# A change to a kernel

A Trainium2 kernel in raw Bass. Each change is traced through the code before it is run; then its result is given, and at the end why.

## The inputs

From the reference program:

~~~python
kernel_name = 'mk_flamingo_gated_d1_seqx_r8_b3ad37'
~~~

The reference program's inputs, by name, type and shape:

~~~text
x: float32 [4, 256, 256]
ctx_1024: float32 [4, 256, 128]
g_xattn: float32 [1]
g_ffn: float32 [1]
L0_xattn_in_proj_w: float32 [256, 128]
L0_xattn_conv_w: float32 [256, 4]
L0_xattn_conv_b: float32 [256]
L0_xattn_x_proj_w: float32 [40, 256]
L0_xattn_dt_proj_w: float32 [256, 8]
L0_xattn_dt_proj_b: float32 [256]
L0_xattn_A_log: float32 [256, 16]
L0_xattn_D: float32 [256]
L0_ffn_gate_w: float32 [8, 256]
L0_ffn_shared_wg: float32 [352, 256]
L0_ffn_shared_wu: float32 [352, 256]
L0_ffn_shared_wd: float32 [256, 352]
L0_ffn_exp_wg: float32 [8, 176, 256]
L0_ffn_exp_wu: float32 [8, 176, 256]
L0_ffn_exp_wd: float32 [8, 256, 176]
~~~

## The kernel

This version passes the check below. Parts that the changes do not touch are left out, as marked.

~~~python
from contextlib import ExitStack
import numpy as np
import concourse.bass as bass
from concourse import mybir
F32 = mybir.dt.float32
BF16 = mybir.dt.bfloat16
U32 = mybir.dt.uint32
ALU = mybir.AluOpType
ACT = mybir.ActivationFunctionType
P = 128
B, L, D = 4, 256, 256
DM, DI, DS, DC, DR = 128, 256, 16, 4, 8
EH = DI // P
LH = L // P
KT = D // P
NE, FF = 8, 176
NU = NE + 2
FCAT = NU * FF
FB = (FCAT + P - 1) // P
LASTF = FCAT - (FB - 1) * P
SCALE = 2.5
EPS = 1e-5
# ... lines 23 to 26 left out
PC_ALOG = PC_D + EH
PC_GX = PC_ALOG + EH * DS
PC_GF = PC_GX + 1
PC_IOTA = PC_GF + 1
NPC = PC_IOTA + NE
# ... lines 32 to 86 stand in the diff
def mixer(nc, ctxT, x, params, w_in, w_x, w_dt, w_gate, w_up, w_down, ident_in, sel_in, out):
    order = schedule()
    with ExitStack() as stack:
        def sb(name, shape, dt=F32):
            return stack.enter_context(nc.sbuf_tensor(name, shape, dt))
        def ps(name, shape, dt=F32):
            return stack.enter_context(nc.psum_tensor(name, shape, dt))
        def sem(name):
            return stack.enter_context(nc.semaphore(name))
        ctx_sb = sb("ctx_sb", [P, B, L])
        x_sb = sb("x_sb", [P, B, LH, D])
        par = sb("par", [P, NPC])
# ... lines 99 to 101 left out
        wg = sb("wg", [P, KT, NE])
        wup = sb("wup", [P, KT, NU, 2 * FF])
        wdn = sb("wdn", [P, FB, D])
        ident = sb("ident", [P, P])
        sel = sb("sel", [P, 2 * DS, P], BF16)
        cwh = sb("cwh", [P, EH * DC + EH])
        aneg = sb("aneg", [P, EH * DS])
        aexp = sb("aexp", [P, EH * DS])
        gtanh = sb("gtanh", [P, 2])
        gates = sb("gates", [P, 2])
        minus_half = sb("minus_half", [P, B * LH])
        zst = sb("zst", [P, B * LH, 6])
        zmv = sb("zmv", [P, B * LH, 2])
        zve = sb("zve", [P, B * LH])
        zrs = sb("zrs", [P, B * LH])
        zn = sb("zn", [P, LH, L])
        zt = sb("zt", [P, LH, L])
        sz = sb("sz", [P, 2, LH, L])
# ... lines 120 to 124 left out
        parts = sb("parts", [XROWS, 2, L], BF16)
# ... lines 126 to 130 left out
        drel = sb("drel", [P, EH, L])
        dy = sb("dy", [P, EH, L])
        dnc = sb("dnc", [P, EH, L])
        dsum = sb("dsum", [P, EH, L])
        delta = sb("delta", [P, 2, EH, L])
# ... lines 136 to 146 stand in the diff
        mv2 = sb("mv2", [P, LH, 2])
        ve2 = sb("ve2", [P, LH])
        rs2 = sb("rs2", [P, LH])
        hn = sb("hn", [P, LH, D])
        hnT = sb("hnT", [P, 2, KT, L])
        rex = sb("rex", [P, LH * NE])
        rs1 = sb("rs1", [P, LH * NE])
        score = sb("score", [P, LH * NE])
        top = sb("top", [P, LH, 8])
        topi = sb("topi", [P, LH, 8], U32)
        topf = sb("topf", [P, LH, 2])
        den = sb("den", [P, LH])
        rden = sb("rden", [P, LH])
        topw = sb("topw", [P, LH, 2])
        pick = sb("pick", [P, LH, 2, NE])
        wtok = sb("wtok", [P, 2, LH, NE])
        tg = sb("tg", [P, 2, FF])
        ag = sb("ag", [P, 2, FF])
        hcat = sb("hcat", [P, 2, FCAT])
# ... lines 166 to 172 stand in the diff
        psD = ps("psD", [P, 2, D])
        d_par, d_ctx0, d_ctx, d_win, d_wx = sem("d_par"), sem("d_ctx0"), sem("d_ctx"), sem("d_win"), sem("d_wx")
        d_wdt, d_id, d_sel, d_x0, d_x = sem("d_wdt"), sem("d_id"), sem("d_sel"), sem("d_x0"), sem("d_x")
        d_wg, d_wup, d_wdn = sem("d_wg"), sem("d_wup"), sem("d_wdn")
# ... lines 177 to 183 stand in the diff
        s_xdbl, s_xd, s_hi, s_rest, s_parts = sem("s_xdbl"), sem("s_xd"), sem("s_hi"), sem("s_rest"), sem("s_parts")
# ... lines 185 to 191 stand in the diff
                                                       sem("s_rex"), sem("s_rt"), sem("s_w"))
        s_up, s_tanh, s_ag, s_mul, s_tr, s_ht, s_dn, s_fin = (sem("s_up"), sem("s_tanh"), sem("s_ag"), sem("s_mul"),
# ... lines 194 to 207 stand in the diff
                return []
            t, j = divmod(u0, NU)
            return [NG * t + g for g in range(NG) if group_last_unit(g) == j]
        block = stack.enter_context(nc.Block())
        @block.sync
        def _(sp):
            sp.dma_start(ctx_sb[:, 0, :], ctxT[:, 0, :]).then_inc(d_ctx0, 16)
            sp.dma_start(wx[:, :, :], w_x).then_inc(d_wx, 16)
            sp.dma_start(sel[0:XROWS, :, :], sel_in).then_inc(d_sel, 16)
            sp.dma_start(x_sb[:, 0], x[0].rearrange("(h p) d -> p h d", p=P)).then_inc(d_x0, 16)
            sp.dma_start(ctx_sb[:, 1:B, :], ctxT[:, 1:B, :]).then_inc(d_ctx, 16)
            for b in range(1, B):
                sp.dma_start(x_sb[:, b], x[b].rearrange("(h p) d -> p h d", p=P)).then_inc(d_x, 16)
            sp.dma_start(wg[:, :, :], w_gate).then_inc(d_wg, 16)
            for k in range(KT):
# ... lines 223 to 225 left out
            for task, i in order:
# ... lines 227 to 229 left out
                elif task == "dt" and i >= 1:
# ... lines 231 to 233 left out
                    sp.dma_start(bb[:, i % 2], brows[i].unsqueeze(0).broadcast_to([P, DS, L])).then_inc(d_bb, 16)
                elif task in ("gate", "flush"):
                    for unit in ([i] if task == "gate" else range(UNITS, UNITS + 4)):
                        for g in groups_after(unit, 4):
                            t, q = divmod(g, NG)
                            if q == NG - 1:
                                b, h = divmod(t, LH)
                                sp.wait_ge(s_fin, t + 1)
                                sp.dma_start(out[b, h * P:(h + 1) * P, :], outb[:, t % 2, :]).then_inc(d_out[t % 2], 16)
            for q in d_out:
                sp.wait_ge(q, 16 * B * LH // 2)
        @block.tensor
        def _(pe):
            psM_read = []
            def take_misc(reader, value):
                if psM_read:
                    pe.wait_ge(*psM_read.pop())
                psM_read.append((reader, value))
            def spread_b(k):
                b = 2 * k // DS
                take_misc(s_bb, k + 1)
                pe.wait_ge(s_parts, b + 1)
                for i in range(2):
                    last = pe.matmul(psM[:, i * L:(i + 1) * L], sel[0:XROWS, (2 * k + i) % DS, :], parts[:, b % 2, :],
                                     start=True, stop=True)
                last.then_inc(s_bps, 1)
            for task, i in order:
                if task == "project":
# ... lines 262 to 267 left out
                    for h in range(EH):
                        last = pe.matmul(psM[:, h * L:(h + 1) * L], win[:, h * P:(h + 1) * P], ctx_sb[:, i, :],
                                         start=True, stop=True)
                    last.then_inc(s_xin, 1)
                elif task == "xproj":
# ... lines 273 to 276 left out
                    for h in range(EH):
                        last = pe.matmul(psM[0:XM, 0:L], wx[:, h, :], u[:, i % 2, h, :], start=(h == 0), stop=(h == EH - 1))
                    last.then_inc(s_xdbl, 1)
                elif task == "dt":
# ... lines 281 to 284 left out
                    for h in range(EH):
                        last = pe.matmul(psM[:, h * L:(h + 1) * L], wdt[XROWS:XM, h * P:(h + 1) * P],
                                         xdbl[XROWS:XM, :], start=True, stop=True)
                    last.then_inc(s_dtp, 1)
                elif task == "spread_b":
                    if i == 0:
# ... lines 291 to 324 stand in the diff
                elif task == "logits":
                    take_misc(s_rex, i + 1)
# ... lines 327 to 335 stand in the diff
                    for unit in ([i] if task == "up" else range(UNITS, UNITS + 4)):
                        if unit < UNITS:
                            t, j = divmod(unit, NU)
# ... lines 339 to 345 stand in the diff
                                last = pe.matmul(psU[:, unit % 2, 0:2 * FF], hnT[:, b % 2, k, lh * P:(lh + 1) * P],
                                                 wup[:, k, j, :], start=(k == 0), stop=(k == KT - 1))
                            last.then_inc(s_up, 1)
                        for g in groups_after(unit, 2):
                            t, q = divmod(g, NG)
                            take_misc(s_ht, g + 1)
                            pe.wait_ge(s_mul, unit - 1)
                            for f in range(*GROUPS[q]):
                                m = P if f < FB - 1 else LASTF
                                c = (f - GROUPS[q][0]) * P
                                last = pe.transpose(psM[0:m, c:c + P], hcat[:, t % 2, f * P:f * P + m], ident[:, :])
                            last.then_inc(s_tr, 1)
                        for g in groups_after(unit, 3):
                            t, q = divmod(g, NG)
# ... lines 360 to 363 left out
                            if q == 0 and t == 0:
                                pe.wait_ge(s_ys, 1)
                            pe.wait_ge(s_ht, g + 1)
                            for f in range(*GROUPS[q]):
                                m = P if f < FB - 1 else LASTF
                                c = (f - GROUPS[q][0]) * P
                                last = pe.matmul(psD[:, 0, :], hT[0:m, g % HT_RING, c:c + P], wdn[0:m, f, :],
                                                 start=(f == 0), stop=(f == FB - 1))
                            last.then_inc(s_dn, 1)
        @block.scalar
        def _(act):
            act.dma_start(par[:, :], params).then_inc(d_par, 16)
            act.dma_start(win[:, :], w_in).then_inc(d_win, 16)
# ... lines 377 to 393 stand in the diff
                act.copy(bb[:, 0, 2 * k:2 * k + 2, :].rearrange("p s l -> p (s l)"), psM[:, :]).then_inc(s_bb, 1)
            for task, i in order:
                if task == "load":
                    act.wait_ge(d_par, 16)
                    act.activation(gtanh[:, :], par[:, PC_GX:PC_GX + 2], ACT.Tanh).then_inc(s_gt, 1)
                    act.activation(aexp[:, :], par[:, PC_ALOG:PC_ALOG + EH * DS], ACT.Exp).then_inc(s_aexp, 1)
                elif task == "project_out":
# ... lines 401 to 405 left out
                    for h in range(EH):
                        act.activation(xh[:, i % 2, h, :], psM[:, h * L:(h + 1) * L], ACT.Identity,
                                       scale=Wh[:, h, DC - 1:DC],
# ... lines 409 to 411 left out
                    act.copy(xraw[:, :, :].rearrange("p h l -> p (h l)"), psM[:, :]).then_inc(s_xh, 1)
# ... lines 413 to 417 left out
                elif task == "xproj_out":
# ... lines 419 to 424 left out
                    act.copy(xdbl[0:XM, :], psM[0:XM, 0:L]).then_inc(s_xd, 1)
                    if i >= 2:
                        act.wait_ge(s_cps, DS * (i - 1))
# ... lines 428 to 430 left out
                    act.copy(parts[:, i % 2, :], xdbl[0:XROWS, :]).then_inc(s_hi, 1)
                elif task == "dt_out":
# ... lines 433 to 435 left out
                    for h in range(EH):
                        act.activation(dabs[:, h, :], psM[:, h * L:(h + 1) * L], ACT.Abs,
                                       bias=par[:, PC_DTB + h:PC_DTB + h + 1]).then_inc(s_soft, 1)
                    for h in range(EH):
                        last = act.activation(drel[:, h, :], psM[:, h * L:(h + 1) * L], ACT.Relu,
                                              bias=par[:, PC_DTB + h:PC_DTB + h + 1])
                        last.then_inc(s_soft, 1)
                elif task == "softplus":
                    act.preload_act_table_set("natural_log_exp_and_others")
                    act.wait_ge(s_soft, 6 * i + 2)
                    act.activation(dexp[:, :, :], dabs[:, :, :], ACT.Exp, scale=-1.0).then_inc(s_soft, 1)
                    act.wait_ge(s_soft, 6 * i + 5)
# ... lines 448 to 454 stand in the diff
                elif task == "spread_b":
                    copy_b(i)
                elif task == "first":
                    exps(0)
                elif task == "scan":
                    if i + 1 < B * DS:
                        exps(i + 1)
                elif task == "z_gate":
                    act.wait_ge(s_zn, LH * (i + 1))
                    if i >= 1:
# ... lines 465 to 479 stand in the diff
                            act.wait_ge(s_up, unit + 1)
                            if unit >= 2:
                                act.wait_ge(s_ag, unit - 1)
                            act.activation(tg[:, unit % 2, :], psU[:, unit % 2, 0:FF], ACT.Tanh,
                                           scale=0.5).then_inc(s_tanh, 1)
                        for g in groups_after(unit, 2):
# ... lines 486 to 489 left out
                            full = sum(1 for f in range(*GROUPS[q]) if f < FB - 1) * P
                            last = act.copy(hT[:, g % HT_RING, 0:full], psM[:, 0:full])
                            if q == NG - 1:
                                last = act.copy(hT[0:LASTF, g % HT_RING, full:full + P], psM[0:LASTF, full:full + P])
                            last.then_inc(s_ht, 1)
        @block.vector
        def _(dve):
            links = [0]
            def link(ins):
                links[0] += 1
                ins.then_inc(s_chain, 1)
                dve.wait_ge(s_chain, links[0])
# ... lines 502 to 507 stand in the diff
                dst = hcat[:, t % 2, j * FF:(j + 1) * FF]
                up = psU[:, unit % 2, FF:2 * FF]
                if j < 2:
# ... lines 511 to 523 stand in the diff
                    dve.wait_ge(s_gt, 1)
                    dve.tensor_scalar(gates[:, :], gtanh[:, :], 0.5, None, ALU.mult).then_inc(s_gates, 1)
                    dve.wait_ge(s_aexp, 1)
                    dve.tensor_scalar(aneg[:, :], aexp[:, :], -1.0, None, ALU.mult).then_inc(s_aneg, 1)
                elif task in ("tap0", "tap1", "tap2"):
# ... lines 529 to 533 left out
                    for h in range(EH):
                        if k >= 1:
                            dve.wait_ge(s_tap, EH * ((DC - 1) * i + k - 1) + h + 1)
                        dve.scalar_tensor_tensor(xh[:, i % 2, h, back:L], xraw[:, h, 0:L - back],
                                                 Wh[:, h, k:k + 1], xh[:, i % 2, h, back:L],
                                                 ALU.mult, ALU.add).then_inc(s_tap, 1)
                elif task == "silu_u":
                    dve.wait_ge(s_tu, i + 1)
                    if i >= 2:
                        dve.wait_ge(s_uD, EH * (i - 1))
                    dve.scalar_tensor_tensor(u[:, i % 2], tu[:, :, :], 1.0, xh[:, i % 2], ALU.add,
                                             ALU.mult).then_inc(s_u, 1)
                elif task == "split":
                    dve.wait_ge(s_hi, i + 1)
                    m1, m2 = 2 * 2 * DS, 2 * DS
                    dve.tensor_tensor(rest1[:, :], xdbl[0:m1, :], parts[0:m1, i % 2, :], ALU.subtract).then_inc(s_rest, 1)
                    dve.wait_ge(s_rest, i + 1)
                    link(dve.tensor_copy(parts[0:m1, i % 2, :], rest1[:, :]))
                    link(dve.tensor_tensor(rest2[:, :], rest1[0:m2, :], parts[0:m2, i % 2, :], ALU.subtract))
                    dve.tensor_copy(parts[0:m2, i % 2, :], rest2[:, :]).then_inc(s_parts, 1)
                elif task == "delta":
                    dve.wait_ge(s_soft, 6 * i + 5)
                    link(dve.tensor_scalar(dy[:, :, :], dexp[:, :, :], 1.0, None, ALU.add))
                    link(dve.scalar_tensor_tensor(dnc[:, :, :], dy[:, :, :], -1.0, dexp[:, :, :], ALU.add, ALU.subtract))
                    link(dve.tensor_tensor(dsum[:, :, :], drel[:, :, :], dnc[:, :, :], ALU.subtract))
                    dve.wait_ge(s_soft, 6 * i + 6)
                    if i >= 2:
                        dve.wait_ge(s_dA, DS * (i - 1))
                        dve.wait_ge(s_dbu, DS * (i - 1))
                    dve.tensor_tensor(delta[:, i % 2], dln[:, :, :], dsum[:, :, :], ALU.add).then_inc(s_delta, 1)
# ... lines 564 to 583 stand in the diff
                    if i == 1:
                        dve.wait_ge(d_x, 16 * (B - 1))
                    for h in range(LH):
                        dve.bn_stats(zst[:, i * LH + h, :], x_sb[:, i, h, :]).then_inc(s_zst, 1)
                    dve.wait_ge(s_zst, LH * (i + 1))
                    for h in range(LH):
                        dve.bn_aggr(zmv[:, i * LH + h, :], zst[:, i * LH + h, :]).then_inc(s_zmv, 1)
                elif task == "z_norm":
# ... lines 592 to 595 left out
                    for h in range(LH):
                        c = i * LH + h
                        dve.tensor_scalar(zn[:, h, :], x_sb[:, i, h, :], zmv[:, c, 0:1], zrs[:, c:c + 1],
                                          ALU.subtract, ALU.mult).then_inc(s_zn, 1)
                elif task == "z_gate":
                    dve.wait_ge(s_zt, i + 1)
# ... lines 602 to 663 stand in the diff
                    for unit in ([i] if task == "gate" else range(UNITS, UNITS + 4)):
                        if unit < UNITS:
                            dve.wait_ge(s_tanh, unit + 1)
                            dve.scalar_tensor_tensor(ag[:, unit % 2, :], tg[:, unit % 2, :], 1.0,
                                                     psU[:, unit % 2, 0:FF], ALU.add, ALU.mult).then_inc(s_ag, 1)
                        for g in groups_after(unit, 4):
                            t, q = divmod(g, NG)
                            if q == NG - 1:
                                b, lh = divmod(t, LH)
                                dve.wait_ge(s_dn, g + 1)
                                if t >= 2:
                                    dve.wait_ge(d_out[t % 2], 16 * (t // 2))
                                dve.scalar_tensor_tensor(outb[:, t % 2, :], psD[:, 0, :], gates[:, 1:2],
                                                         x2[:, b, lh, :], ALU.mult, ALU.add).then_inc(s_fin, 1)
# ... lines 678 to 712 stand in the diff
                        pool.wait_ge(s_mh, 1)
                    c = slice(i * LH, (i + 1) * LH)
                    pool.tensor_scalar(zve[:, c], zmv[:, c, 1], EPS, None, ALU.add).then_inc(s_zve, 1)
# ... lines 716 to 727 stand in the diff
    from concourse.bass_utils import run_bass_kernel_spmd
    a = {k: np.asarray(v) for k, v in inputs.items()}
    def halves(w):
        return w.reshape(w.shape[0], -1, P).transpose(2, 1, 0)
    def channels(w):
        return w.reshape(EH, P, -1).transpose(1, 0, 2).reshape(P, -1)
    params = np.concatenate([
        channels(a["L0_xattn_conv_w"]), channels(a["L0_xattn_conv_b"]), channels(a["L0_xattn_dt_proj_b"]),
        channels(a["L0_xattn_D"]), channels(a["L0_xattn_A_log"]),
        np.broadcast_to(a["g_xattn"].reshape(1, 1), (P, 1)), np.broadcast_to(a["g_ffn"].reshape(1, 1), (P, 1)),
        np.broadcast_to(np.arange(NE, dtype=np.float32), (P, NE))], axis=1)
# ... lines 739 to 742 left out
    rows = np.arange(XROWS) % (2 * DS)
    arrays = {
# ... lines 745 to 751 left out
        "w_up": both.reshape(NU, 2 * FF, KT, P).transpose(3, 2, 0, 1),
        "w_down": np.concatenate([a["L0_ffn_shared_wd"].T, a["L0_ffn_exp_wd"].transpose(0, 2, 1).reshape(NE * FF, D)]),
        "ident": np.eye(P, dtype=np.float32),
        "sel": np.broadcast_to((rows[:, None] == np.arange(2 * DS))[:, :, None], (XROWS, 2 * DS, P)).astype(ml_dtypes.bfloat16),
# ... lines 756 to 758 left out
    args = [nc.dram_tensor(k, v.shape, mybir.dt.from_np(v.dtype), kind="ExternalInput").ap() for k, v in arrays.items()]
    out = nc.dram_tensor("out_0", (B, L, D), F32, kind="ExternalOutput").ap()
    mixer(nc, *args, out)
    return run_bass_kernel_spmd(nc, [arrays], core_ids=[0]).results[0]["out_0"]
~~~

## The check

Each version is built for the chip and then run in the instruction-level simulator with its race detector on. The run must end, and the outputs must be finite and agree with the reference within bounds. A version can fail by a data race, a semaphore race, a deadlock, NaN or inf, wrong values, a read of memory that it has not written, or a refusal by the build. The simulator fills memory that was never written with NaN and refuses most reads of bytes that still belong to an earlier tile.

## Change 1, to the kernel above

~~~diff
--- before.py
+++ after.py
@@ -32,55 +32,81 @@
 XROWS = 3 * 2 * DS
 XM = XROWS + DR
 DA_RING, DBU_RING, PROD_RING, HT_RING = 2, 3, 3, 3
+STEPS = B * DS
+SPLIT = (0, B - 1)
+PARTS = [(b, lo, lo + n) for b in range(B) for n in ([1] if b in SPLIT else [LH]) for lo in range(0, LH, n)]
+W = EH * L
 UNITS = B * LH * NU
-FIRST_UNIT = 6
+FIRST_UNIT = 5
+UNITS_PER_STEP = (1.0, 1.3, 1.3, 1.3, 1.0)
 GROUPS = [(0, 4), (4, 8), (8, 12), (12, FB)]
 NG = len(GROUPS)
 def group_last_unit(g):
     return (min(GROUPS[g][1] * P, FCAT) - 1) // FF
+def part_end(p):
+    b, lo, hi = PARTS[p]
+    return b * DS + hi * DS // LH
+def part_of(m):
+    return next(p for p in range(len(PARTS)) if m < part_end(p))
+def step_range(m):
+    b, n = divmod(m, DS)
+    if b not in SPLIT:
+        return b, n, 1, 0, L
+    half, k = divmod(n, DS // LH)
+    return b, LH * k, LH, half * P, (half + 1) * P
+def expert_schedule():
+    at, room, step = {}, 0.0, 0
+    for unit in range(UNITS):
+        t = unit // NU
+        first = next(part_end(p) for p, (b, lo, hi) in enumerate(PARTS) if t < b * LH + hi) + FIRST_UNIT
+        if unit % NU >= 2:
+            first += 2
+        while step < first or room < 1.0:
+            step += 1
+            room = min(room, 0.99) + UNITS_PER_STEP[min(step // DS, B)]
+        room -= 1.0
+        at.setdefault(step, []).append(unit)
+    return at
 def schedule():
-    steps = B * DS
     before = {3: (["project"], ["project_out"], []), 4: ([], [], ["tap0"]), 5: ([], [], ["tap1"]),
               6: ([], [], ["tap2"]), 7: ([], ["tanh_u"], ["silu_u"]), 8: (["xproj"], ["xproj_out"], []),
               9: (["dt"], ["dt_out"], ["split"]), 10: ([], ["softplus"], []), 11: ([], ["skip"], ["delta"])}
     behind = {1: ([], [], ["gate_y"]), 2: (["to_tokens"], [], ["residual"]), 3: ([], [], ["norm"]),
               4: (["to_features"], ["to_features_out"], []), 5: (["logits"], ["logits_out"], []), 6: ([], [], ["route"])}
-    z = {0: ["z_stats"], 12: ["z_norm"], 14: ["z_gate"]}
     order = [("load", 0)]
     for n in sorted(before):
         order += [(t, 0) for part in before[n] for t in part]
-    order += [("first", 0), ("spread_b", 0)]
-    unit_at = {}
-    for u in range(UNITS):
-        b, j = divmod(u, LH * NU)
-        unit_at.setdefault(DS * (b + 1) + FIRST_UNIT + j * DS // (LH * NU), []).append(u)
-    for s in range(DS * (B + 1) + FIRST_UNIT + DS):
+    order += [("first", 0), ("spread_b", 0), ("spread_b", 1)]
+    unit_at = expert_schedule()
+    for s in range(max(max(unit_at), STEPS + max(behind)) + 1):
         b, n = divmod(s, DS)
         units = unit_at.get(s, [])
         if units:
             order.append(("up", units[0]))
-        if 1 <= s <= steps:
-            order.append(("spread_c", s - 1))
+        if s < STEPS:
+            order.append(("spread_c", s))
         if units:
             order.append(("gate", units[0]))
         fill, read, follow = [], [], []
-        for table, of in ((behind, b - 1), (before, b + 1)):
-            if 0 <= of < B and n in table:
-                for a, part in zip((fill, read, follow), table[n]):
+        for table, of, k in [(behind, p, s - part_end(p)) for p in range(len(PARTS))] + [(before, b + 1, n)]:
+            if k in table and (table is behind or of < B):
+                for a, part in zip((fill, read, follow), table[k]):
                     a += [(t, of) for t in part]
-        if b < B and n in z:
-            follow += [(t, b) for t in z[n]]
+        if b < B:
+            z = {0: "z_stats", 4: "z_norm", 6: "z_gate"} if b in SPLIT else {0: "z_stats", 12: "z_norm", 14: "z_gate"}
+            if n in z:
+                follow.append((z[n], b))
         order += fill
-        if s < steps:
+        if s < STEPS:
             order.append(("scan", s))
         if units:
             order.append(("mul", units[0]))
         order += read
-        if 1 <= s <= steps:
+        if 1 <= s <= STEPS:
             order.append(("prod", s - 1))
         order += follow
-        if s % 2 == 0 and s + 2 < DS:
-            order.append(("spread_b", s // 2 + 1))
+        if 2 <= s + 2 < DS // 2:
+            order.append(("spread_b", s + 2))
         for u in units[1:]:
             order += [("up", u), ("gate", u), ("mul", u)]
     return order + [("flush", UNITS)]
@@ -136,11 +162,12 @@
         du = sb("du", [P, 2, EH, L])
         uD = sb("uD", [P, 2, EH, L])
         bb = sb("bb", [P, 2, DS, L])
-        dbu = sb("dbu", [P, DBU_RING, EH, L])
-        hs = sb("hs", [P, 2, EH, L])
-        prod = sb("prod", [P, PROD_RING, EH, L])
-        acc = sb("acc", [P, 2, EH, L])
-        ysum = sb("ysum", [P, EH, L])
+        dbu = sb("dbu", [P, DBU_RING, W])
+        hs = sb("hs", [P, 2, W])
+        prod = sb("prod", [P, PROD_RING, W])
+        acc = sb("acc", [P, 2, W])
+        carry = sb("carry", [P, DS // LH, LH * EH])
+        ysum = sb("ysum", [P, EH, P])
         yg = sb("yg", [P, EH, L])
         x2 = x_sb
         st2 = sb("st2", [P, LH, 6])
@@ -166,7 +193,7 @@
         hT = sb("hT", [P, HT_RING, 4 * P])
         outb = sb("outb", [P, 2, D])
         brows = nc.dram_tensor("brows", (B, DS, L), F32).ap()
-        psA = ps("psA", [P, DA_RING, EH, L])
+        psA = ps("psA", [P, DA_RING, W])
         psC = ps("psC", [P, 2, 512])
         psM = ps("psM", [P, 512])
         psU = ps("psU", [P, 2, 512])
@@ -177,7 +204,7 @@
         d_brow, d_bb = sem("d_brow"), sem("d_bb")
         d_out = [sem("d_out0"), sem("d_out1")]
         s_half, s_aexp, s_aneg, s_gt, s_gates = sem("s_half"), sem("s_aexp"), sem("s_aneg"), sem("s_gt"), sem("s_gates")
-        s_mh, s_zero = sem("s_mh"), sem("s_zero")
+        s_mh, s_zero, s_odd = sem("s_mh"), sem("s_zero"), sem("s_odd")
         s_zst, s_zmv, s_zve, s_zrs, s_zn, s_zt, s_sz = (sem("s_zst"), sem("s_zmv"), sem("s_zve"), sem("s_zrs"),
                                                        sem("s_zn"), sem("s_zt"), sem("s_sz"))
         s_xin, s_xh, s_tap, s_tu, s_u = sem("s_xin"), sem("s_xh"), sem("s_tap"), sem("s_tu"), sem("s_u")
@@ -185,7 +212,8 @@
         s_dtp, s_soft, s_del, s_delta, s_du, s_uD = (sem("s_dtp"), sem("s_soft"), sem("s_del"), sem("s_delta"),
                                                     sem("s_du"), sem("s_uD"))
         s_bps, s_bb, s_cps, s_dA, s_dbu = sem("s_bps"), sem("s_bb"), sem("s_cps"), sem("s_dA"), sem("s_dbu")
-        s_scan, s_prod, s_add, s_nsum = sem("s_scan"), sem("s_prod"), sem("s_add"), sem("s_nsum")
+        s_scan, s_prod, s_add, s_nsum, s_carry = (sem("s_scan"), sem("s_prod"), sem("s_add"), sem("s_nsum"),
+                                                     sem("s_carry"))
         s_ys, s_yg, s_yT, s_x2, s_st2, s_mv2, s_ve2, s_rs2 = (sem("s_ys"), sem("s_yg"), sem("s_yT"), sem("s_x2"),
                                                              sem("s_st2"), sem("s_mv2"), sem("s_ve2"), sem("s_rs2"))
         s_hn, s_hT2, s_hnT, s_log, s_rex, s_rt, s_w = (sem("s_hn"), sem("s_hT2"), sem("s_hnT"), sem("s_log"),
@@ -194,14 +222,19 @@
                                                              sem("s_tr"), sem("s_ht"), sem("s_dn"), sem("s_fin"))
         s_chain = sem("s_chain")
         Wh = cwh[:, 0:EH * DC].rearrange("p (h k) -> p h k", h=EH)
-        def wide(ap, n):
-            return ap.unsqueeze(1).broadcast_to([ap.shape[0], n, ap.shape[1]])
+        def tile(ap, ns):
+            return ap.rearrange("p (s h l) -> p s h l", s=ns, h=EH)
         def on_pe(m):
-            return m < DS and m % 2 == 1
+            return m < part_end(0)
         def added(m):
-            if on_pe(m):
-                return s_nsum, m // 2 + 1
-            return s_add, (m // 2 + 1 if m < DS else m - DS // 2 + 1)
+            return (s_nsum, m + 1) if on_pe(m) else (s_add, m + 1 - part_end(0))
+        def carried(m):
+            return DS // LH * SPLIT.index(m // DS) + m % (DS // LH) + 1
+        def tiles(p):
+            b, lo, hi = PARTS[p]
+            return b, range(lo, hi), b * LH + hi
+        def sums_before(p):
+            return sum(b in SPLIT for b, lo, hi in PARTS[:p])
         def groups_after(unit, lag):
             u0 = unit - lag
             if u0 < 0 or u0 >= UNITS:
@@ -291,34 +324,38 @@
                         pe.wait_ge(d_sel, 16)
                     spread_b(i)
                 elif task == "spread_c":
-                    b, n = divmod(i, DS)
+                    b, s0, ns, l0, l1 = step_range(i)
                     if i == 0:
                         pe.wait_ge(d_sel, 16)
                     if i % DS == 0:
                         pe.wait_ge(s_parts, b + 1)
                     if i >= 2:
                         pe.wait_ge(s_prod, i - 1)
-                    pe.matmul(psC[:, i % 2, 0:L], sel[0:XROWS, DS + n, :], parts[:, b % 2, :],
-                              start=True, stop=True).then_inc(s_cps, 1)
+                    for j in range(ns):
+                        last = pe.matmul(psC[:, i % 2, j * P:j * P + l1 - l0], sel[0:XROWS, DS + s0 + j, :],
+                                         parts[:, b % 2, l0:l1], start=True, stop=True)
+                    last.then_inc(s_cps, 1)
                 elif task == "prod" and on_pe(i):
-                    if i == 1:
+                    if i == 0:
                         pe.wait_ge(d_id, 16)
                     pe.wait_ge(s_prod, i + 1)
-                    pe.matmul(psD[:, :, :], ident[:, :], prod[:, i % PROD_RING], start=(i == 1),
-                              stop=(i == DS - 1)).then_inc(s_nsum, 1)
+                    for j in range(LH):
+                        last = pe.matmul(psD[:, 0, :], ident[:, :], prod[:, i % PROD_RING, j * EH * P:(j + 1) * EH * P],
+                                         start=(i == 0 and j == 0), stop=(i == part_end(0) - 1 and j == LH - 1))
+                    last.then_inc(s_nsum, 1)
                 elif task == "to_tokens":
                     take_misc(s_x2, i + 1)
                     pe.wait_ge(s_yg, i + 1)
-                    for lh in range(LH):
+                    for lh in tiles(i)[1]:
                         for h in range(EH):
                             last = pe.transpose(psM[:, lh * D + h * P:lh * D + (h + 1) * P],
                                                 yg[:, h, lh * P:(lh + 1) * P], ident[:, :])
                     last.then_inc(s_yT, 1)
                 elif task == "to_features":
                     take_misc(s_hnT, i + 1)
-                    pe.wait_ge(s_hn, LH * (i + 1))
+                    pe.wait_ge(s_hn, tiles(i)[2])
                     for k in range(KT):
-                        for lh in range(LH):
+                        for lh in tiles(i)[1]:
                             last = pe.transpose(psM[:, k * L + lh * P:k * L + (lh + 1) * P],
                                                 hn[:, lh, k * P:(k + 1) * P], ident[:, :])
                     last.then_inc(s_hT2, 1)
@@ -327,9 +364,9 @@
                     if i == 0:
                         pe.wait_ge(d_wg, 16)
                     pe.wait_ge(s_hnT, i + 1)
-                    for lh in range(LH):
+                    for lh in tiles(i)[1]:
                         for k in range(KT):
-                            last = pe.matmul(psM[:, lh * NE:(lh + 1) * NE], hnT[:, i % 2, k, lh * P:(lh + 1) * P],
+                            last = pe.matmul(psM[:, lh * NE:(lh + 1) * NE], hnT[:, tiles(i)[0] % 2, k, lh * P:(lh + 1) * P],
                                              wg[:, k, :], start=(k == 0), stop=(k == KT - 1))
                     last.then_inc(s_log, 1)
                 if task in ("up", "flush"):
@@ -339,7 +376,8 @@
                             b, lh = divmod(t, LH)
                             if unit == 0:
                                 pe.wait_ge(d_wup, 16 * KT)
-                            pe.wait_ge(s_hnT, b + 1)
+                            if j == 0:
+                                pe.wait_ge(s_hnT, 1 + next(p for p in range(len(PARTS)) if t < tiles(p)[2]))
                             if unit >= 2:
                                 pe.wait_ge(s_mul, unit - 1)
                             for k in range(KT):
@@ -377,17 +415,21 @@
             act.dma_start(wdt[XROWS:XM, :], w_dt).then_inc(d_wdt, 16)
             act.dma_start(ident[:, :], ident_in).then_inc(d_id, 16)
             def exps(m):
-                b, n = divmod(m, DS)
-                if n == 0:
+                b, s0, ns, l0, l1 = step_range(m)
+                first = 0 if b in SPLIT else 1
+                if m % DS == 0:
                     act.wait_ge(s_delta, b + 1)
                 if m == 0:
                     act.wait_ge(s_aneg, 1)
-                    act.wait_ge(s_zero, 1)
+                if first and m < DS + DA_RING:
+                    act.wait_ge(s_zero, m - DS + 1)
                 if m >= DA_RING:
                     act.wait_ge(s_scan, m - DA_RING + 1)
-                for h in range(EH):
-                    last = act.activation(psA[:, m % DA_RING, h, 1:L], delta[:, b % 2, h, 1:L], ACT.Exp,
-                                          scale=aneg[:, h * DS + n:h * DS + n + 1])
+                dst = tile(psA[:, m % DA_RING], ns)
+                for j in range(ns):
+                    for h in range(EH):
+                        last = act.activation(dst[:, j, h, first:], delta[:, b % 2, h, l0 + first:l1], ACT.Exp,
+                                              scale=aneg[:, h * DS + s0 + j:h * DS + s0 + j + 1])
                 last.then_inc(s_dA, 1)
             def copy_b(k):
                 act.wait_ge(s_bps, k + 1)
@@ -448,7 +490,9 @@
                     act.activation(dln[:, :, :], dexp[:, :, :], ACT.Ln, bias=1.0).then_inc(s_soft, 1)
                 elif task == "skip":
                     if i >= 2:
-                        act.wait_ge(*added(DS * (i - 2)))
+                        act.wait_ge(*added(DS * (i - 2) + (part_end(0) if i - 2 in SPLIT else 0)))
+                    if i == 2:
+                        act.wait_ge(s_yg, 1)
                     for h in range(EH):
                         act.activation(uD[:, i % 2, h, :], u[:, i % 2, h, :], ACT.Copy,
                                        scale=par[:, PC_D + h:PC_D + h + 1]).then_inc(s_uD, 1)
@@ -465,15 +509,18 @@
                         act.wait_ge(s_sz, i)
                     act.activation(zt[:, :, :], zn[:, :, :], ACT.Tanh, scale=0.5).then_inc(s_zt, 1)
                 elif task == "to_features_out":
+                    b, lhs, _ = tiles(i)
                     act.wait_ge(s_hT2, i + 1)
-                    if i >= 2:
-                        act.wait_ge(s_up, LH * NU * (i - 1))
-                    act.copy(hnT[:, i % 2, :, :].rearrange("p k l -> p (k l)"), psM[:, :]).then_inc(s_hnT, 1)
+                    if b >= 2:
+                        act.wait_ge(s_up, LH * NU * (b - 1))
+                    c = slice(lhs[0] * P, (lhs[-1] + 1) * P)
+                    act.copy(hnT[:, b % 2, :, c], psM.rearrange("p (k l) -> p k l", k=KT)[:, :, c]).then_inc(s_hnT, 1)
                 elif task == "logits_out":
                     act.wait_ge(s_log, i + 1)
                     if i >= 1:
                         act.wait_ge(s_w, i)
-                    act.activation(rex[:, :], psM[:, 0:LH * NE], ACT.Exp, scale=-1.0).then_inc(s_rex, 1)
+                    c = slice(tiles(i)[1][0] * NE, (tiles(i)[1][-1] + 1) * NE)
+                    act.activation(rex[:, c], psM[:, c], ACT.Exp, scale=-1.0).then_inc(s_rex, 1)
                 if task in ("up", "flush"):
                     for unit in ([i] if task == "up" else range(UNITS, UNITS + 4)):
                         if unit < UNITS:
@@ -502,6 +549,7 @@
             def mul(unit):
                 t, j = divmod(unit, NU)
                 b, lh = divmod(t, LH)
+                part = next(p for p in range(len(PARTS)) if t < tiles(p)[2])
                 if j == 0 and t >= 2:
                     dve.wait_ge(s_tr, NG * (t - 1))
                 dve.wait_ge(s_ag, unit + 1)
@@ -511,13 +559,12 @@
                     last = dve.tensor_tensor(dst, ag[:, unit % 2, :], up, ALU.mult)
                 else:
                     if j == 2:
-                        dve.wait_ge(s_w, b + 1)
+                        dve.wait_ge(s_w, part + 1)
                     last = dve.scalar_tensor_tensor(dst, up, wtok[:, b % 2, lh, j - 2:j - 1], ag[:, unit % 2, :],
                                                     ALU.mult, ALU.mult)
                 last.then_inc(s_mul, 1)
             for task, i in order:
                 if task == "load":
-                    dve.memset(psA[:, :, :, 0:1], 0.0).then_inc(s_zero, 1)
                     dve.memset(minus_half[:, :], -0.5).then_inc(s_mh, 1)
                     dve.wait_ge(d_par, 16)
                     dve.tensor_scalar(cwh[:, :], par[:, PC_CONVW:PC_DTB], 0.5, None, ALU.mult).then_inc(s_half, 1)
@@ -564,20 +611,39 @@
                     dve.wait_ge(s_delta, i + 1)
                     dve.tensor_tensor(du[:, i % 2], delta[:, i % 2], u[:, i % 2], ALU.mult).then_inc(s_du, 1)
                 elif task == "scan":
+                    b, s0, ns, l0, l1 = step_range(i)
                     dve.wait_ge(s_dA, i + 1)
                     dve.wait_ge(s_dbu, i + 1)
                     if i >= 2:
                         dve.wait_ge(s_prod, i - 1)
-                    flat = "p h l -> p (h l)"
-                    dve.tensor_tensor_scan(hs[:, i % 2].rearrange(flat), psA[:, i % DA_RING].rearrange(flat),
-                                           dbu[:, i % DBU_RING].rearrange(flat), 0.0, ALU.mult, ALU.add).then_inc(s_scan, 1)
+                    if ns == 1:
+                        dve.tensor_tensor_scan(hs[:, i % 2], psA[:, i % DA_RING], dbu[:, i % DBU_RING], 0.0,
+                                               ALU.mult, ALU.add).then_inc(s_scan, 1)
+                    else:
+                        if l0:
+                            dve.wait_ge(s_carry, carried(i))
+                        for c in range(LH * EH):
+                            r = slice(c * P, (c + 1) * P)
+                            start = carry[:, s0 // LH, c:c + 1] if l0 else 0.0
+                            last = dve.tensor_tensor_scan(hs[:, i % 2, r], psA[:, i % DA_RING, r],
+                                                          dbu[:, i % DBU_RING, r], start, ALU.mult, ALU.add)
+                        last.then_inc(s_scan, 1)
+                        if b == 0 and i >= DS - DA_RING:
+                            dve.wait_ge(s_scan, i + 1)
+                            dve.memset(psA[:, i % DA_RING].rearrange("p (h l) -> p h l", h=EH)[:, :, 0:1],
+                                       0.0).then_inc(s_zero, 1)
                 elif task == "prod":
+                    b, s0, ns, l0, l1 = step_range(i)
                     dve.wait_ge(s_scan, i + 1)
+                    if ns > 1 and l0 == 0:
+                        dve.tensor_copy(carry[:, s0 // LH, :],
+                                        hs[:, i % 2].rearrange("p (c l) -> p c l", l=P)[:, :, P - 1]).then_inc(s_carry, 1)
                     dve.wait_ge(s_cps, i + 1)
                     if i >= PROD_RING:
                         dve.wait_ge(*added(i - PROD_RING))
-                    dve.tensor_tensor(prod[:, i % PROD_RING], hs[:, i % 2], wide(psC[:, i % 2, 0:L], EH),
-                                      ALU.mult).then_inc(s_prod, 1)
+                    c = psC[:, i % 2, 0:ns * (l1 - l0)].rearrange("p (s l) -> p s l", s=ns)
+                    dve.tensor_tensor(tile(prod[:, i % PROD_RING], ns), tile(hs[:, i % 2], ns),
+                                      c.unsqueeze(2).broadcast_to([P, ns, EH, l1 - l0]), ALU.mult).then_inc(s_prod, 1)
                 elif task == "z_stats":
                     if i == 0:
                         dve.wait_ge(d_x0, 16)
@@ -602,62 +668,73 @@
                     dve.scalar_tensor_tensor(sz[:, i % 2], zt[:, :, :], 1.0, zn[:, :, :], ALU.add,
                                              ALU.mult).then_inc(s_sz, 1)
                 elif task == "gate_y":
-                    dve.wait_ge(s_sz, i + 1)
-                    if i >= 1:
-                        dve.wait_ge(s_yT, i)
-                    if i == 0:
-                        dve.wait_ge(s_nsum, DS // 2)
-                        dve.wait_ge(*added(DS - 2))
-                        dve.tensor_tensor(ysum[:, :, :], psD[:, :, :], acc[:, 0], ALU.add).then_inc(s_ys, 1)
-                        dve.wait_ge(s_ys, 1)
+                    b, lhs, _ = tiles(i)
+                    l0, l1 = lhs[0] * P, (lhs[-1] + 1) * P
+                    dve.wait_ge(*added(part_end(i) - 1))
+                    if b in SPLIT:
+                        if i == 0:
+                            dve.wait_ge(s_uD, EH)
+                            a0, a1 = psD[:, 0, :].rearrange("p (h l) -> p h l", h=EH), uD[:, 0, :, l0:l1]
+                        else:
+                            a0, a1 = (tile(acc[:, i % 2], LH)[:, j] for j in range(LH))
+                        dve.tensor_tensor(ysum[:, :, :], a0, a1, ALU.add).then_inc(s_ys, 1)
+                        dve.wait_ge(s_ys, sums_before(i) + 1)
                         y = ysum[:, :, :]
                     else:
-                        dve.wait_ge(*added(DS * (i + 1) - 1))
-                        y = acc[:, i % 2]
-                    dve.tensor_tensor(yg[:, :, :], y, sz[:, i % 2], ALU.mult).then_inc(s_yg, 1)
+                        y = tile(acc[:, i % 2], 1)[:, 0]
+                    dve.wait_ge(s_sz, b + 1)
+                    if i >= 1:
+                        dve.wait_ge(s_yT, i)
+                    dve.tensor_tensor(yg[:, :, l0:l1], y, sz[:, b % 2, :, l0:l1], ALU.mult).then_inc(s_yg, 1)
                 elif task == "residual":
+                    b, lhs, done = tiles(i)
+                    r = slice(lhs[0], lhs[-1] + 1)
                     dve.wait_ge(s_yT, i + 1)
                     if i == 0:
                         dve.wait_ge(s_gates, 1)
-                    dve.scalar_tensor_tensor(x2[:, i].rearrange("p h d -> p (h d)"), psM[:, :], gates[:, 0:1],
-                                             x_sb[:, i].rearrange("p h d -> p (h d)"), ALU.mult, ALU.add).then_inc(s_x2, 1)
+                    dve.scalar_tensor_tensor(x2[:, b, r], psM.rearrange("p (h d) -> p h d", h=LH)[:, r], gates[:, 0:1],
+                                             x_sb[:, b, r], ALU.mult, ALU.add).then_inc(s_x2, 1)
                     dve.wait_ge(s_x2, i + 1)
-                    for h in range(LH):
-                        dve.bn_stats(st2[:, h, :], x2[:, i, h, :]).then_inc(s_st2, 1)
-                    dve.wait_ge(s_st2, LH * (i + 1))
+                    for h in lhs:
+                        dve.bn_stats(st2[:, h, :], x2[:, b, h, :]).then_inc(s_st2, 1)
+                    dve.wait_ge(s_st2, done)
                     if i >= 1:
                         dve.wait_ge(s_rs2, i)
-                    for h in range(LH):
+                    for h in lhs:
                         dve.bn_aggr(mv2[:, h, :], st2[:, h, :]).then_inc(s_mv2, 1)
                 elif task == "norm":
+                    b, lhs, done = tiles(i)
                     dve.wait_ge(s_rs2, i + 1)
-                    dve.wait_ge(s_mv2, LH * (i + 1))
+                    dve.wait_ge(s_mv2, done)
                     if i >= 1:
                         dve.wait_ge(s_hT2, i)
-                    for h in range(LH):
-                        dve.tensor_scalar(hn[:, h, :], x2[:, i, h, :], mv2[:, h, 0:1], rs2[:, h:h + 1],
+                    for h in lhs:
+                        dve.tensor_scalar(hn[:, h, :], x2[:, b, h, :], mv2[:, h, 0:1], rs2[:, h:h + 1],
                                           ALU.subtract, ALU.mult).then_inc(s_hn, 1)
                 elif task == "route":
+                    b, lhs, _ = tiles(i)
+                    r = slice(lhs[0], lhs[-1] + 1)
+                    c = slice(lhs[0] * NE, (lhs[-1] + 1) * NE)
                     dve.wait_ge(s_rex, i + 1)
-                    link(dve.tensor_scalar(rs1[:, :], rex[:, :], 1.0, None, ALU.add))
-                    link(dve.reciprocal(score[:, :], rs1[:, :]))
-                    for h in range(LH):
+                    link(dve.tensor_scalar(rs1[:, c], rex[:, c], 1.0, None, ALU.add))
+                    link(dve.reciprocal(score[:, c], rs1[:, c]))
+                    for h in lhs:
                         last = dve.max(top[:, h, :], score[:, h * NE:(h + 1) * NE])
                     link(last)
-                    for h in range(LH):
+                    for h in lhs:
                         last = dve.max_index(topi[:, h, :], top[:, h, :], score[:, h * NE:(h + 1) * NE])
                     link(last)
-                    dve.tensor_copy(topf[:, :, :], topi[:, :, 0:2])
-                    link(dve.scalar_tensor_tensor(den[:, :], top[:, :, 0], 1e-20, top[:, :, 1], ALU.add, ALU.add))
-                    link(dve.reciprocal(rden[:, :], den[:, :]))
-                    link(dve.scalar_tensor_tensor(topw[:, :, :], top[:, :, 0:2], SCALE,
-                                                  rden[:, :].unsqueeze(2).broadcast_to([P, LH, 2]), ALU.mult, ALU.mult))
-                    for h in range(LH):
-                        for r in range(2):
-                            last = dve.tensor_scalar(pick[:, h, r, :], par[:, PC_IOTA:PC_IOTA + NE], topf[:, h, r:r + 1],
-                                                     topw[:, h, r:r + 1], ALU.is_equal, ALU.mult)
+                    dve.tensor_copy(topf[:, r, :], topi[:, r, 0:2])
+                    link(dve.scalar_tensor_tensor(den[:, r], top[:, r, 0], 1e-20, top[:, r, 1], ALU.add, ALU.add))
+                    link(dve.reciprocal(rden[:, r], den[:, r]))
+                    link(dve.scalar_tensor_tensor(topw[:, r, :], top[:, r, 0:2], SCALE,
+                                                  rden[:, r].unsqueeze(2).broadcast_to([P, len(lhs), 2]), ALU.mult, ALU.mult))
+                    for h in lhs:
+                        for k in range(2):
+                            last = dve.tensor_scalar(pick[:, h, k, :], par[:, PC_IOTA:PC_IOTA + NE], topf[:, h, k:k + 1],
+                                                     topw[:, h, k:k + 1], ALU.is_equal, ALU.mult)
                     link(last)
-                    dve.tensor_tensor(wtok[:, i % 2], pick[:, :, 0, :], pick[:, :, 1, :], ALU.add).then_inc(s_w, 1)
+                    dve.tensor_tensor(wtok[:, b % 2, r], pick[:, r, 0, :], pick[:, r, 1, :], ALU.add).then_inc(s_w, 1)
                 elif task == "mul":
                     mul(i)
                 if task in ("gate", "flush"):
@@ -678,35 +755,44 @@
         @block.gpsimd
         def _(pool):
             def times_b(m):
-                b, n = divmod(m, DS)
-                if n == 0:
+                b, s0, ns, l0, l1 = step_range(m)
+                if m % DS == 0:
                     pool.wait_ge(s_du, b + 1)
-                if b == 0 and n % 2 == 0:
-                    pool.wait_ge(s_bb, n // 2 + 1)
-                if b >= 1 and n == 0:
+                if m < DS // LH:
+                    pool.wait_ge(s_bb, m + 1)
+                if b >= 1 and m % DS == 0:
                     pool.wait_ge(d_bb, 16 * b)
                 if m >= DBU_RING:
                     pool.wait_ge(s_scan, m - DBU_RING + 1)
-                pool.tensor_tensor(dbu[:, m % DBU_RING], du[:, b % 2], wide(bb[:, b % 2, n, :], EH),
+                shape = [P, ns, EH, l1 - l0]
+                pool.tensor_tensor(tile(dbu[:, m % DBU_RING], ns),
+                                   du[:, b % 2, :, l0:l1].unsqueeze(1).broadcast_to(shape),
+                                   bb[:, b % 2, s0:s0 + ns, l0:l1].unsqueeze(2).broadcast_to(shape),
                                    ALU.mult).then_inc(s_dbu, 1)
             for task, i in order:
                 if task == "spread_b" and i == 0:
                     times_b(0)
                 elif task == "scan":
-                    if i + 1 < B * DS:
+                    if i + 1 < STEPS:
                         times_b(i + 1)
                 elif task == "prod" and not on_pe(i):
-                    b, n = divmod(i, DS)
+                    b, s0, ns, l0, l1 = step_range(i)
+                    p = part_of(i)
+                    dst, new = tile(acc[:, p % 2], ns), tile(prod[:, i % PROD_RING], ns)
                     pool.wait_ge(s_prod, i + 1)
-                    if n == 0:
+                    if s0 == 0:
                         pool.wait_ge(s_uD, EH * (b + 1))
-                        if b >= 2:
-                            pool.wait_ge(s_yg, b - 1)
-                        before = uD[:, b % 2]
+                        if p >= 2:
+                            pool.wait_ge(s_yg, p - 1)
+                        if ns > 1:
+                            pool.tensor_copy(dst[:, 1], new[:, 1]).then_inc(s_odd, 1)
+                        last = pool.tensor_tensor(dst[:, 0], uD[:, b % 2, :, l0:l1], new[:, 0], ALU.add)
                     else:
-                        pool.wait_ge(*added(i - 2 if b == 0 else i - 1))
-                        before = acc[:, b % 2]
-                    pool.tensor_tensor(acc[:, b % 2], before, prod[:, i % PROD_RING], ALU.add).then_inc(s_add, 1)
+                        pool.wait_ge(*added(i - 1))
+                        if ns > 1:
+                            pool.wait_ge(s_odd, sums_before(p))
+                        last = pool.tensor_tensor(acc[:, p % 2], acc[:, p % 2], prod[:, i % PROD_RING], ALU.add)
+                    last.then_inc(s_add, 1)
                 elif task == "z_stats":
                     pool.wait_ge(s_zmv, LH * (i + 1))
                     if i == 0:
@@ -716,12 +802,14 @@
                     pool.wait_ge(s_zve, i + 1)
                     pool.tensor_tensor(zrs[:, c], zve[:, c], minus_half[:, c], ALU.pow).then_inc(s_zrs, 1)
                 elif task == "residual":
-                    pool.wait_ge(s_mv2, LH * (i + 1))
-                    if i >= 1:
-                        pool.wait_ge(s_hn, LH * i)
-                    pool.tensor_scalar(ve2[:, :], mv2[:, :, 1], EPS, None, ALU.add).then_inc(s_ve2, 1)
+                    b, lhs, done = tiles(i)
+                    r = slice(lhs[0], lhs[-1] + 1)
+                    pool.wait_ge(s_mv2, done)
+                    if i >= 1:
+                        pool.wait_ge(s_hn, tiles(i - 1)[2])
+                    pool.tensor_scalar(ve2[:, r], mv2[:, r, 1], EPS, None, ALU.add).then_inc(s_ve2, 1)
                     pool.wait_ge(s_ve2, i + 1)
-                    pool.tensor_tensor(rs2[:, :], ve2[:, :], minus_half[:, 0:LH], ALU.pow).then_inc(s_rs2, 1)
+                    pool.tensor_tensor(rs2[:, r], ve2[:, r], minus_half[:, 0:len(lhs)], ALU.pow).then_inc(s_rs2, 1)
 def kernel(**inputs):
     import concourse.bacc as bacc
     import ml_dtypes
~~~

### Trace

1. The hunks in order.
- Constants and schedule: new `PARTS`, `SPLIT`, `step_range`, `expert_schedule`. `spread_c` moves to step s, `spread_b` covers s+2, and the z tasks come earlier for batches 0 and 3.
- Buffers: `dbu`, `hs`, `prod`, `acc` and `psA` become flat with width 512; `carry` is new; `ysum` is halved.
- Semaphores `s_odd` and `s_carry` are new. Helpers `tile`, `on_pe`, `added`, `carried`, `tiles` and `sums_before` are new or altered.
- PE: `spread_c` does `ns` matmuls. `prod` sums into `psD[:, 0, :]`. Transposes and logits go by part, and the `s_hnT` wait goes by part.
- ACT: `exps` covers two states of half the length. `skip`, `hnT` and `rex` waits and slices change.
- DVE: `psA` zeros are written after scans 14 and 15. Scans are chunked, with carry. `gate_y`, `residual`, `norm` and `route` go by part.
- Pool: 4-D `times_b`, split accumulation, and part slices of `ve2` and `rs2`.

2. Parts. `PARTS` = (0,0,1),(0,1,2),(1,0,2),(2,0,2),(3,0,1),(3,1,2). The ends are 8, 16, 32, 48, 56, 64. `step_range(0)` = (0,0,2,0,128), `step_range(8)` = (0,0,2,128,256), `step_range(16)` = (1,0,1,0,256), `step_range(63)` = (3,14,2,128,256). Every state and half is visited once.

3. Zero columns. `load` no longer clears `psA`. Could batch 1 read an unwritten or nonzero column 0? In batch 0 `first` is 0, so `exps` writes all 512 columns. Scans 14 and 15 each wait `s_scan` i+1, then memset columns 0 and 256 of slots 0 and 1, giving `s_zero` 1 and 2. `exps(16)` waits for 1 and `exps(17)` for 2, and both then write from column 1. The columns survive batches 1 and 2, and batch 3 overwrites them with real values. Each slot is one 2 KiB bank. While slot 0 is cleared, ACT can only be in slot 1, and `exps(16)` is held by `s_zero`. No collision follows.

4. Carry. Scan 0 runs four chunks c = j*2+h with start 0.0. `prod(0)` waits `s_scan` 1 and copies column 127 of each chunk to `carry[:, 0, 0:4]`. Scan 8 waits `carried(8)` = 1 and reads the same c order. Scan 15 waits for 8. Scan 56 waits for 8+0+1 = 9, which `prod(48)` supplies. Overwriting `carry` in `prod(48)` follows `s_scan` 49, so scan 8's reads have ended. `hs` is reused by scan i after `s_prod` i-1; that increment sits on an instruction after the copy in the strict FIFO of VectorE, as the Trainium skill's PSUM page describes.

5. Inputs of the scan. `times_b` forms [128,2,2,128]: `du` has steps (0,256,1), `bb` has (256,0,1), and the output is dense. That is three free dimensions, within the three 3-D patterns. `bb` states 2m and 2m+1 come from `copy_b(m)`, and the wait is `s_bb` m+1 for m < 8. `spread_b` is issued for 0 and 1 first, then 2 to 7 in steps 0 to 5. `times_b(2)` is placed in step 1, after `spread_b(2)` in step 0. The order closes for all eight. Steps 8 to 15 follow the last of these waits on Pool.

6. C rows. `spread_c(s)` waits `s_prod` s-1, so for step 9 it needs `prod(7)`, placed in step 8. The two matmuls fill columns 0:128 and 128:256 of one bank with `start=True`. The second clears bits and not data, and nothing accumulates there. `prod` reads one PSUM operand, shape [128,2,2,128], with three free dimensions.

7. PE sum. Does `start` survive the split? Matmuls for steps 0 to 7 give 16 writes to the same 256 columns of `psD`, with start only at (0,0) and stop at (7,1). No other group touches the bank: the first expert down matmul waits `s_ys` 1. `gate_y(0)` in step 9 waits `added(7)` = `s_nsum` 8, adds `uD` for positions 0:128, and waits `s_uD` 2.

8. Pool sums. For part 1, step 8: the copy of state 1 raises `s_odd` to 1, and the add of `uD` to state 0 raises `s_add` to 1. Step 9 waits `s_add` 1 and `s_odd` ≥ `sums_before(1)` = 1. Part 4 gives 2 against `sums_before(4)` = 2, and part 5 gives 3 against 3. Part 0 never raises `s_odd`, which explains the offset. Could `prod(11)` overwrite slot 2 while the copy of step 8 reads it? It waits `s_add` 1, from the add queued behind that copy; each Q7 core finishes its share of one instruction before the next, and completion joins all eight, by the Trainium skill's GPSIMD page. The copy is therefore over. `acc` reuse waits `s_yg` p-1: at step 56 it is 4, so `gate_y(3)` has read slot 1.

9. `gate_y`. `s_ys` waits are 1, 2, 3, 4 for parts 0, 1, 4, 5, matching the increments. Overwriting `ysum` in part 1 follows `residual(0)`, whose `s_yT` 1 depends on `s_yg` 1. `yg` halves wait `s_yT` i. `sz` for batch 0 is made at step 6, before step 9; batch 3's at step 54, before 57. `z_norm` at step 4 reads `x_sb` before `residual(0)` at step 10 writes it. `z_norm`'s own waits are in omitted lines.

10. `uD` reuse. `skip(2)` at step 27 waits `added(8)` = `s_add` 1 and `s_yg` 1, which covers both readers of slot 0. `skip(3)` waits `added(16)` = `s_add` 9, the only reader of slot 1.

11. Part chain. `done` is 1, 2, 4, 6, 7, 8, equal to the running counts of `s_st2`, `s_mv2` and `s_hn`. Part 1 transposes into `psM` columns 256:512 and `residual` reads `[:, 1:2]` of the (h d) view, the same columns. `to_features` for part 0 writes 0:128 and 256:384, the columns that the copy reads. Logits of part 1 use columns 8:16 in PE, ACT and `rex`. The `route` slices have shapes [128,n], [128,n,2] and [128,n,8], all consistent; the inner loop variable is renamed to `k`, so `r` stays a slice. `psM.rearrange` is called on the handle and not on `psM[:, :]`. A tensor object offers `rearrange` in the same way, so no refusal shows.

12. Expert units. Units 0, 1, 2 fall at steps 13, 14, 15; 3 and 4 at 16; 10 at 21; 12 at 23; 19 at 28; 20 at 37; 22 at 39; 39 at 52; 40 at 53; 42 at 55; 59 at 69; 60 at 70; 79 at 89. `hnT` part 0 comes at step 12 and part 1 at 20. `route(0)` comes at 14 before unit 2; `route(1)` at 22 before unit 12; `route(2)` at 38 before 22; `route(3)` at 54 before 42. Can `to_features_out` of part 4 at step 60 deadlock on `s_up` 40? Unit 39 is issued at step 52, so no. Part 3 at step 52 needs 20, from step 28. `wtok[1]` is rewritten at 62, after its last read at step 52.

13. `psM` order. In step 9 only `dt(1)` fills it, step 10 `to_tokens(0)`, step 12 `to_features(0)`, step 13 `logits(0)`. `take_misc` waits carry part indices matching one increment per part. DVE at step 10 waits `s_yT` 1, and PE needs only `s_yg` 1 from step 9 and the earlier `psM` reader. No cycle appears. After step 64 only parts 4 and 5 and units remain, and all fall before `flush`.

14. Space shrinks: `ysum` loses 1024 bytes per partition and `carry` adds 128. PSUM stays at eight banks.

15. No fault was found. The riskiest new access is the memset of column 0 in `psA` between batches 0 and 1. It closes with `act.wait_ge(s_zero, m - DS + 1)` together with `dve.wait_ge(s_scan, i + 1)`. What remains is the omitted lines and the handle's `rearrange`. The forecast is a pass.

Verdict before the run: it passes the check (chance of passing: 88 in 100).

### Result

The version passed the check.

## Why change 1 passed

A near version deadlocked:

~~~text
DeadlockException: Deadlock detected!
simulate(): machine quiescent with 18 timeline(s) still parked — deadlock:
  Core 0: DVE waits for an instruction of its own.
  Core 0: DVE is stuck at I-2100 (TensorScalarPtr, kernel.py:561): s_w (Sem172) is 0 and must be >= 1. DVE I-2124 (TensorTensor, kernel.py:735) would add 1, but comes 13 instructions after this wait, on the same engine; 5 more instructions would add to it.
  Core 0: ACT is stuck at I-1206 (EventSemaphore, just before kernel.py:528): s_up (Sem173) is 4 and must be >= 5. PE I-258 (Matmult, kernel.py:382) would add 1, but comes 3 instructions after I-254, where PE is stuck; 75 more instructions would add to it.
[cut]
~~~

From that version to this one:

~~~diff
--- before.py
+++ after.py
@@ -60,7 +60,9 @@
         t = unit // NU
         first = next(part_end(p) for p, (b, lo, hi) in enumerate(PARTS) if t < b * LH + hi) + FIRST_UNIT
+        if unit % NU >= 2:
+            first += 2
         while step < first or room < 1.0:
             step += 1
-            room = min(room, 1.0) + UNITS_PER_STEP[min(step // DS, B)]
+            room = min(room, 0.99) + UNITS_PER_STEP[min(step // DS, B)]
         room -= 1.0
         at.setdefault(step, []).append(unit)
~~~

The easiest place to break was the DVE order between `route` and the first routed expert unit. `mul` with j == 2 executes `dve.wait_ge(s_w, part + 1)`, and `s_w` is raised only by `route`, on the same in-order engine. `route` comes at `part_end` + 6, in `follow`, after that step's `("mul", units[0])`.

The near version has cap 1.0 and no `first += 2`. At step 13 `room` is 2.0, so units 0 and 1 both land there; at step 14 `room` is 1.0 and unit 2 is `units[0]`. Its `mul` precedes `route(0)`, also in step 14. This is the message's DVE wait: `s_w` is 0, and the increment comes 13 instructions later on DVE. ACT's wait for `s_up` 5 follows, likely because PE waits for `s_prod` 14 in `spread_c(15)`.

Here `first += 2` puts unit 2 no earlier than 8 + 5 + 2 = 15. The 0.99 cap alone would also give 15, but not protect part 2: units 20 and 21 share step 37, and unit 22 could head step 38, where `route(2)` sits. With `first += 2` unit 22 is at 39. That variant was not run. The rule comes from the code and the message.

On a chip. No chip run of this version is shown, and a pass in the simulator leaves that open.

The trace in hindsight. Step 12 decided it: `route(0)` at 14 before unit 2 at 15, and `route(2)` at 38 before unit 22 at 39. Its unit steps recount correctly. It does not say that `route` follows the same step's first `mul`, and step 15 ranked the `psA` memset above this margin.

Step 13 is false in "After step 64 only parts 4 and 5 and units remain": part 4's tasks fall at steps 57 to 62, so of the parts only part 5 remains.

Step 11 guessed that the handle offers `rearrange`; the pass settles that for the build. Step 9 left `z_norm`'s own waits to omitted lines.

To carry over. When a generated schedule places a consumer and its producer on one in-order engine, compute the step of the first dependent consumer for each part, and check the order of tasks inside a step wherever the two can share it.
